# Moving the denominator sums of the bidirectional WKV conditioning between the Vector and GpSimd engines, with new step counts and prologue order

A Trainium2 kernel in raw Bass, reviewed for correctness before it was run.

## The reference

~~~python
import numpy as np
import jax
import jax.numpy as jnp
def _softmax(x, axis=-1):
    return jax.nn.softmax(x, axis=axis)
def _gelu(x):
    return jax.nn.gelu(x, approximate=True)
def _silu(x):
    return jax.nn.silu(x)
def _sigmoid(x):
    return jax.nn.sigmoid(x)
def _layernorm(x, axis=-1, eps=1e-05):
    m = jnp.mean(x, axis=axis, keepdims=True)
    v = jnp.var(x, axis=axis, keepdims=True)
    return (x - m) / jnp.sqrt(v + eps)
def _scatter_add(tgt, idx, src, axis=0):
    return tgt.at[idx].add(src)
def _segment_sum(src, seg, n):
    return jax.ops.segment_sum(src, seg, n)
kernel_name = 'mk_adaln_attn_ffn_d1_seqx_r8_47e517'
def setup_inputs(seed: int=0):
    np.random.seed(seed)
    _w = jnp.asarray
    def _rec_inputs():
        import jax
        import jax.numpy as jnp
        _rk = jax.random.key(seed)
        x = -0.000125 + 0.9999 * jax.random.normal(jax.random.fold_in(_rk, 1), (4, 256, 256), jnp.float32)
        _lenS = 256 - jax.random.randint(jax.random.fold_in(_rk, 7), (4,), 0, max(1, 256 // 4) + 1, jnp.int32)
        _lenS2 = 256 - jax.random.randint(jax.random.fold_in(_rk, 8), (4,), 0, max(1, 256 // 4) + 1, jnp.int32)
        fside_BxSxS_0 = -1.52775e-05 + 0.999936 * jax.random.normal(jax.random.fold_in(_rk, 11), (4, 256, 256), jnp.float32)
        cond_512 = -5.03954e-05 + 1.00559 * jax.random.normal(jax.random.fold_in(_rk, 12), (4, 64), jnp.float32)
        return (x, fside_BxSxS_0, cond_512)
    x, fside_BxSxS_0, cond_512 = _rec_inputs()
    def _L0_cond_setup():
        import jax, jax.numpy as jnp
        from jax import lax
        import numpy as np
        B, T, C, TD = (8, 256, 256, 64)
        def _bi_wkv(r, k, v, w, u, time_emb):
            tf = jax.nn.sigmoid(jnp.sum(time_emb, axis=-1))[:, None, None]
            decay = jnp.exp(-jnp.exp(w.astype(jnp.float32)))[None, :] * (0.5 + 0.5 * tf[:, :, 0])
            kf = k.astype(jnp.float32)
            vf = v.astype(jnp.float32)
            ek = jnp.exp(jnp.minimum(kf, 30.0))
            ekv = ek * vf
            def step(carry, x):
                a, b = carry
                ekv_t, ek_t = x
                a = a * decay + ekv_t
                b = b * decay + ek_t
                return ((a, b), (a, b))
            ekv_t = jnp.swapaxes(ekv, 0, 1)
            ek_t = jnp.swapaxes(ek, 0, 1)
            init = (jnp.zeros_like(decay), jnp.zeros_like(decay))
            _, (nf, df) = lax.scan(step, init, (ekv_t, ek_t))
            _, (nb, db) = lax.scan(step, init, (ekv_t, ek_t), reverse=True)
            nf = jnp.swapaxes(nf, 0, 1)
            df = jnp.swapaxes(df, 0, 1)
            nb = jnp.swapaxes(nb, 0, 1)
            db = jnp.swapaxes(db, 0, 1)
            euk = jnp.exp(jnp.minimum(u.astype(jnp.float32)[None, None, :] + kf, 30.0))
            num = nf + nb - ekv + euk * vf
            den = df + db - ek + euk
            base = jax.nn.sigmoid(r.astype(jnp.float32)) * (num / jnp.maximum(den, 1e-08))
            out = base * (0.8 + 0.2 * tf)
            return out.astype(r.dtype)
        key = jax.random.key(seed)
        ks = jax.random.split(key, 6)
        return {'r': jax.random.normal(ks[0], (B, T, C), dtype=jnp.float32), 'k': jax.random.normal(ks[1], (B, T, C), dtype=jnp.float32), 'v': jax.random.normal(ks[2], (B, T, C), dtype=jnp.float32), 'w': jax.random.normal(ks[3], (C,), dtype=jnp.float32), 'u': jax.random.normal(ks[4], (C,), dtype=jnp.float32), 'time_emb': jax.random.normal(ks[5], (B, TD), dtype=jnp.float32)}
    _L0_cond_all = _L0_cond_setup()
    _L0_cond_in = {k: v for k, v in _L0_cond_all.items() if k in ('w', 'u')}
    del _L0_cond_all
    def _L0_attn_setup():
        import jax, jax.numpy as jnp
        import numpy as np
        key = jax.random.key(seed)
        ks = jax.random.split(key, 5)
        B, S, D = (1, 512, 256)
        H, Dh = (16, 128)
        scale = 1.0 / np.sqrt(D).astype(np.float32)
        return {'x': jax.random.normal(ks[0], (B, S, D), dtype=jnp.float32), 'W_K': jax.random.normal(ks[1], (H, Dh, D), dtype=jnp.float32) * scale, 'W_Q': jax.random.normal(ks[2], (H, Dh, D), dtype=jnp.float32) * scale, 'W_V': jax.random.normal(ks[3], (H, Dh, D), dtype=jnp.float32) * scale, 'W_O': jax.random.normal(ks[4], (D, H * Dh), dtype=jnp.float32) * scale}
    _L0_attn_all = _L0_attn_setup()
    _L0_attn_in = {k: v for k, v in _L0_attn_all.items() if k in ('W_K', 'W_Q', 'W_V', 'W_O')}
    del _L0_attn_all
    def _L0_cond2_setup():
        import jax, jax.numpy as jnp
        from jax import lax
        import numpy as np
        B, T, C, TD = (8, 256, 256, 64)
        def _bi_wkv(r, k, v, w, u, time_emb):
            tf = jax.nn.sigmoid(jnp.sum(time_emb, axis=-1))[:, None, None]
            decay = jnp.exp(-jnp.exp(w.astype(jnp.float32)))[None, :] * (0.5 + 0.5 * tf[:, :, 0])
            kf = k.astype(jnp.float32)
            vf = v.astype(jnp.float32)
            ek = jnp.exp(jnp.minimum(kf, 30.0))
            ekv = ek * vf
            def step(carry, x):
                a, b = carry
                ekv_t, ek_t = x
                a = a * decay + ekv_t
                b = b * decay + ek_t
                return ((a, b), (a, b))
            ekv_t = jnp.swapaxes(ekv, 0, 1)
            ek_t = jnp.swapaxes(ek, 0, 1)
            init = (jnp.zeros_like(decay), jnp.zeros_like(decay))
            _, (nf, df) = lax.scan(step, init, (ekv_t, ek_t))
            _, (nb, db) = lax.scan(step, init, (ekv_t, ek_t), reverse=True)
            nf = jnp.swapaxes(nf, 0, 1)
            df = jnp.swapaxes(df, 0, 1)
            nb = jnp.swapaxes(nb, 0, 1)
            db = jnp.swapaxes(db, 0, 1)
            euk = jnp.exp(jnp.minimum(u.astype(jnp.float32)[None, None, :] + kf, 30.0))
            num = nf + nb - ekv + euk * vf
            den = df + db - ek + euk
            base = jax.nn.sigmoid(r.astype(jnp.float32)) * (num / jnp.maximum(den, 1e-08))
            out = base * (0.8 + 0.2 * tf)
            return out.astype(r.dtype)
        key = jax.random.key(seed)
        ks = jax.random.split(key, 6)
        return {'r': jax.random.normal(ks[0], (B, T, C), dtype=jnp.float32), 'k': jax.random.normal(ks[1], (B, T, C), dtype=jnp.float32), 'v': jax.random.normal(ks[2], (B, T, C), dtype=jnp.float32), 'w': jax.random.normal(ks[3], (C,), dtype=jnp.float32), 'u': jax.random.normal(ks[4], (C,), dtype=jnp.float32), 'time_emb': jax.random.normal(ks[5], (B, TD), dtype=jnp.float32)}
    _L0_cond2_all = _L0_cond2_setup()
    _L0_cond2_in = {k: v for k, v in _L0_cond2_all.items() if k in ('w', 'u')}
    del _L0_cond2_all
    def _L0_ffn_setup():
        import jax, jax.numpy as jnp
        import numpy as np
        B, S, D, E, TOPK = (4, 256, 256, 8, 2)
        key = jax.random.key(seed)
        k1, k2, k3 = jax.random.split(key, 3)
        x = jax.random.normal(k1, (B, S, D), dtype=jnp.float32)
        gate_w = jax.random.normal(k2, (E, D), dtype=jnp.float32) * 0.02
        expert_w = jax.random.normal(k3, (E, D, D), dtype=jnp.float32) / np.sqrt(D)
        expert_b = jnp.zeros((E, D), dtype=jnp.float32)
        return {'x': x, 'gate_w': gate_w, 'expert_w': expert_w, 'expert_b': expert_b}
    _L0_ffn_all = _L0_ffn_setup()
    _L0_ffn_in = {k: v for k, v in _L0_ffn_all.items() if k in ('gate_w', 'expert_w', 'expert_b')}
    del _L0_ffn_all
    return {'x': x, 'fside_BxSxS_0': fside_BxSxS_0, 'cond_512': cond_512, 'L0_cond_w': _L0_cond_in['w'], 'L0_cond_u': _L0_cond_in['u'], 'L0_attn_W_K': _L0_attn_in['W_K'], 'L0_attn_W_Q': _L0_attn_in['W_Q'], 'L0_attn_W_V': _L0_attn_in['W_V'], 'L0_attn_W_O': _L0_attn_in['W_O'], 'L0_cond2_w': _L0_cond2_in['w'], 'L0_cond2_u': _L0_cond2_in['u'], 'L0_ffn_gate_w': _L0_ffn_in['gate_w'], 'L0_ffn_expert_w': _L0_ffn_in['expert_w'], 'L0_ffn_expert_b': _L0_ffn_in['expert_b']}
def reference(x, fside_BxSxS_0, cond_512, L0_cond_w, L0_cond_u, L0_attn_W_K, L0_attn_W_Q, L0_attn_W_V, L0_attn_W_O, L0_cond2_w, L0_cond2_u, L0_ffn_gate_w, L0_ffn_expert_w, L0_ffn_expert_b):
    import jax
    import jax.numpy as jnp
    def _L0_cond_ref(r, k, v, w, u, time_emb):
        import jax, jax.numpy as jnp
        from jax import lax
        import numpy as np
        B, T, C, TD = (8, 256, 256, 64)
        def _bi_wkv(r, k, v, w, u, time_emb):
            tf = jax.nn.sigmoid(jnp.sum(time_emb, axis=-1))[:, None, None]
            decay = jnp.exp(-jnp.exp(w.astype(jnp.float32)))[None, :] * (0.5 + 0.5 * tf[:, :, 0])
            kf = k.astype(jnp.float32)
            vf = v.astype(jnp.float32)
            ek = jnp.exp(jnp.minimum(kf, 30.0))
            ekv = ek * vf
            def step(carry, x):
                a, b = carry
                ekv_t, ek_t = x
                a = a * decay + ekv_t
                b = b * decay + ek_t
                return ((a, b), (a, b))
            ekv_t = jnp.swapaxes(ekv, 0, 1)
            ek_t = jnp.swapaxes(ek, 0, 1)
            init = (jnp.zeros_like(decay), jnp.zeros_like(decay))
            _, (nf, df) = lax.scan(step, init, (ekv_t, ek_t))
            _, (nb, db) = lax.scan(step, init, (ekv_t, ek_t), reverse=True)
            nf = jnp.swapaxes(nf, 0, 1)
            df = jnp.swapaxes(df, 0, 1)
            nb = jnp.swapaxes(nb, 0, 1)
            db = jnp.swapaxes(db, 0, 1)
            euk = jnp.exp(jnp.minimum(u.astype(jnp.float32)[None, None, :] + kf, 30.0))
            num = nf + nb - ekv + euk * vf
            den = df + db - ek + euk
            base = jax.nn.sigmoid(r.astype(jnp.float32)) * (num / jnp.maximum(den, 1e-08))
            out = base * (0.8 + 0.2 * tf)
            return out.astype(r.dtype)
        return _bi_wkv(r, k, v, w, u, time_emb)
    def _L0_attn_ref(x, W_K, W_Q, W_V, W_O):
        import jax, jax.numpy as jnp
        import numpy as np
        b, pos, d_model = x.shape
        d_head = W_K.shape[1]
        k = jnp.einsum('ihd,bpd->biph', W_K, x)
        q = jnp.einsum('ihd,bpd->biph', W_Q, x)
        v = jnp.einsum('ihd,bpd->biph', W_V, x)
        scores = jnp.einsum('biph,biqh->biqp', k, q)
        mask = jnp.tril(jnp.ones((pos, pos), dtype=x.dtype))
        masked = scores * mask - jnp.float32(10000000000.0) * (1.0 - mask)
        attn = jax.nn.softmax(masked / jnp.sqrt(jnp.float32(d_head)), axis=-1)
        z = jnp.einsum('biqp,biph->biqh', attn, v)
        z_flat = jnp.transpose(z, (0, 2, 1, 3)).reshape(b, pos, -1)
        out = jnp.einsum('df,bqf->bqd', W_O, z_flat)
        return out
    def _L0_cond2_ref(r, k, v, w, u, time_emb):
        import jax, jax.numpy as jnp
        from jax import lax
        import numpy as np
        B, T, C, TD = (8, 256, 256, 64)
        def _bi_wkv(r, k, v, w, u, time_emb):
            tf = jax.nn.sigmoid(jnp.sum(time_emb, axis=-1))[:, None, None]
            decay = jnp.exp(-jnp.exp(w.astype(jnp.float32)))[None, :] * (0.5 + 0.5 * tf[:, :, 0])
            kf = k.astype(jnp.float32)
            vf = v.astype(jnp.float32)
            ek = jnp.exp(jnp.minimum(kf, 30.0))
            ekv = ek * vf
            def step(carry, x):
                a, b = carry
                ekv_t, ek_t = x
                a = a * decay + ekv_t
                b = b * decay + ek_t
                return ((a, b), (a, b))
            ekv_t = jnp.swapaxes(ekv, 0, 1)
            ek_t = jnp.swapaxes(ek, 0, 1)
            init = (jnp.zeros_like(decay), jnp.zeros_like(decay))
            _, (nf, df) = lax.scan(step, init, (ekv_t, ek_t))
            _, (nb, db) = lax.scan(step, init, (ekv_t, ek_t), reverse=True)
            nf = jnp.swapaxes(nf, 0, 1)
            df = jnp.swapaxes(df, 0, 1)
            nb = jnp.swapaxes(nb, 0, 1)
            db = jnp.swapaxes(db, 0, 1)
            euk = jnp.exp(jnp.minimum(u.astype(jnp.float32)[None, None, :] + kf, 30.0))
            num = nf + nb - ekv + euk * vf
            den = df + db - ek + euk
            base = jax.nn.sigmoid(r.astype(jnp.float32)) * (num / jnp.maximum(den, 1e-08))
            out = base * (0.8 + 0.2 * tf)
            return out.astype(r.dtype)
        return _bi_wkv(r, k, v, w, u, time_emb)
    def _L0_ffn_ref(x, gate_w, expert_w, expert_b):
        import jax, jax.numpy as jnp
        import numpy as np
        B, S, D, E, TOPK = (4, 256, 256, 8, 2)
        batch_shape = x.shape[:-1]
        xf = x.reshape(-1, x.shape[-1])
        T = xf.shape[0]
        logits = jnp.einsum('td,ed->te', xf, gate_w)
        top_w, top_i = jax.lax.top_k(logits, TOPK)
        top_w = jax.nn.softmax(top_w.astype(jnp.float32), axis=-1).astype(x.dtype)
        gates = jnp.zeros((T, logits.shape[-1]), dtype=x.dtype)
        gates = gates.at[jnp.arange(T)[:, None], top_i].set(top_w)
        y = jnp.einsum('td,edo->eto', xf, expert_w) + expert_b[:, None, :]
        out = jnp.einsum('te,eto->to', gates, y)
        return out.reshape(*batch_shape, -1)
    x = x + _L0_attn_ref(_L0_cond_ref(x, fside_BxSxS_0, fside_BxSxS_0, L0_cond_w, L0_cond_u, cond_512), L0_attn_W_K, L0_attn_W_Q, L0_attn_W_V, L0_attn_W_O)
    x = x + _L0_ffn_ref(_L0_cond2_ref(x, fside_BxSxS_0, fside_BxSxS_0, L0_cond2_w, L0_cond2_u, cond_512), L0_ffn_gate_w, L0_ffn_expert_w, L0_ffn_expert_b)
    return x
_drawn_inputs = setup_inputs
def setup_inputs(seed=0):
    import zlib
    import numpy as np
    out = dict(_drawn_inputs(seed))
    spreads = {'L0_ffn_expert_b': (0.0, 0.1)}
    factors = {}
    for name, (base, spread) in spreads.items():
        noise = np.random.default_rng([zlib.crc32(name.encode()), seed]).standard_normal(out[name].shape)
        drawn = base * np.exp(spread * noise) if base else spread * noise
        out[name] = jnp.asarray(drawn.astype(out[name].dtype))
    for name, factor in factors.items():
        out[name] = (out[name] * factor).astype(out[name].dtype)
    return out
~~~

## The kernel before

This version passed the check below.

Parts that the change does not touch are left out, as marked.

~~~python
import concourse.bass as bass
import concourse.mybir as mybir
from concourse.alu_op_type import AluOpType as ALU
ACT = mybir.ActivationFunctionType
AX = mybir.AxisListType
F32, F32R, F16 = mybir.dt.float32, mybir.dt.float32r, mybir.dt.float16
BF16, U32 = mybir.dt.bfloat16, mybir.dt.uint32
P = 128
B, T, C = 4, 256, 256
TD = 64
H, DH = 16, 128
E = 8
CB = C // P
N = B * T
PAIR = 2 * T
NPAIR = B // 2
GROUPS, GH = 4, 4
HEADS = NPAIR * GH
TB = PAIR // P
SLOT = CB * GH * DH
SLOT_Q, SLOT_K, SLOT_V, SLOT_O = range(4)
EXPERT_SLOTS = (SLOT_V, SLOT_Q, SLOT_K, SLOT_O)
SCALE = float(DH) ** -0.5
MASKED = -1e10
LIFT = 2.0 ** 15
PROJ_AHEAD = TB + 2
PROJ_GROUP = HEADS * 2 + NPAIR * TB
UNITS_GROUP = HEADS * 2
ZO_GROUP = HEADS + NPAIR * CB
COND1_DVE, COND1_ACT, COND1_POOL = 17, 4, 5
GATE_STEPS = 3 + 4 * TB
COND2_DVE, COND2_ACT, COND2_POOL = 17, 3, 5
def head_plan(group):
    proj, zo = 0, (1 + CB if group == "first" else 0)
    steps = []
    for p in range(NPAIR):
        for h in range(GH):
            last_pair = group == "last" and p == NPAIR - 1
            step = {"p": p, "h": h, "hd": p * GH + h}
            step["next_qk"] = not (last_pair and h == GH - 1)
            if step["next_qk"]:
                step["q"] = proj
                proj += 1
                step["k"] = proj
                proj += 1
            step["v"] = []
            chunks = ([[], [], [0, 1], [2, 3]] if group == "first" else [[0], [], [1], [2, 3]]) if p == 0 else [[], [], [0, 1], [2, 3]]
            if not last_pair:
                for t in chunks[h]:
                    step["v"].append((t, proj))
                    proj += 1
            step["o"] = []
            if h == 1 and not (group == "first" and p == 0):
                for c in range(CB):
                    step["o"].append((c, zo))
                    zo += 1
            step["prev"] = not (group == "first" and p == 0 and h == 0)
            step["prev_h"], step["prev_p"] = (h - 1) % GH, p if h else 1 - p
            step["prev_units"] = [2 * step["hd"] - 2, 2 * step["hd"] - 1] if step["prev"] else []
            step["z"] = zo
            zo += step["prev"]
            steps.append(step)
    return steps
FIRST, MIDDLE, LAST = head_plan("first"), head_plan("middle"), head_plan("last")
PROJ_TOTAL = PROJ_AHEAD + PROJ_GROUP * (GROUPS - 1) + max(s["k"] for s in LAST if s["next_qk"]) + 1
def zo_base(g):
    return ZO_GROUP * g - 1 - CB
ZO_UNITS = zo_base(GROUPS)
ZO_TOTAL = ZO_UNITS + 1
ZO_X0 = zo_base(GROUPS - 1) + LAST[GH + 1]["o"][-1][1] + 1
def proj_base(g):
    return PROJ_GROUP * g + PROJ_AHEAD
def proj_bank(i):
    return i % 3
def zo_bank(i):
    return (i + zo_base(0)) % 2
def last_event(plan, p, kind):
    return max(e for s in plan if s["p"] == p for _, e in s[kind])
def build(nc, ctx, ap):
    def sb(name, shape, dt):
        return ctx.enter_context(nc.sbuf_tensor(name, shape, dt))
    def sem(name):
        return ctx.enter_context(nc.semaphore(name))
# ... lines 84 to 96 left out
    tdec = sb("tdec", [P, B], F32)
    tout = sb("tout", [P, B], F32)
    ew = sb("ew", [P, 2, CB], F32)
    decay = sb("decay", [P, 2, CB, B], F32)
    tiles = sb("tiles", [P, 2, 7, CB, T], F32)
    ratio2 = sb("ratio2", [P, CB, N], F32)
    y2 = sb("y2", [P, CB, N], F32)
    y_hi = sb("y_hi", [P, CB, N], F32R)
    y_lo = sb("y_lo", [P, CB, N], F32R)
    raw = sb("raw", [P, 4, CB, GH * DH], F32)
    w_hi = sb("w_hi", [P, 4, CB, GH * DH], F32R)
    w_lo = sb("w_lo", [P, 4, CB, GH * DH], F32R)
    qk_hi = sb("qk_hi", [P, 2, 2, PAIR], F32R)
    qk_lo = sb("qk_lo", [P, 2, 2, PAIR], F32R)
    v_hi = sb("v_hi", [P, NPAIR, TB, GH * DH], F32R)
    v_lo = sb("v_lo", [P, NPAIR, TB, GH * DH], F32R)
    top = sb("top", [P, 2, 2], F32)
# ... lines 114 to 130 left out
    gates = sb("gates", [P, NPAIR, TB, E], F32)
    gatesT = tiles[0:E, 0, 2:2 + NPAIR].rearrange("e p c n -> e p (c n)")
    acc = fT[:, :, :].rearrange("p c (k o) -> p (c k) o", o=C)
    def ps(name, dt=F32):
        return ctx.enter_context(nc.psum_tensor(name, [P, 512 if dt == F32 else 1024], dt))
# ... lines 136 to 146 left out
    pre_dve, pre_act = sem("pre_dve"), sem("pre_act")
    c1_dve, c1_act, c1_pool = ([sem(f"c1_{n}{k}") for k in range(2)] for n in ("dve", "act", "pool"))
    c2_dve, c2_act, c2_pool = sem("c2_dve"), sem("c2_act"), sem("c2_pool")
    yhi_done, ylo_done = sem("yhi_done"), sem("ylo_done")
    whi_v, whi_qk, whi_o = sem("whi_v"), sem("whi_qk"), sem("whi_o")
    wlo_v, wlo_qk, wlo_o = sem("wlo_v"), sem("wlo_qk"), sem("wlo_o")
# ... lines 153 to 186 left out
            sp.wait_ge(expert_read, (k // TB) * 4 * TB + 3 * TB + k % TB + 1)
            sp.dma_start(ap["out"][k * P:(k + 1) * P, :], acc[:, k, :]).then_inc(stored, 16)
        sp.wait_ge(stored, 16 * NPAIR * TB)
    EK, EUK, EKV, DF, DB, NF, NB = range(7)
    VCOPY = tiles[:, 1, 6]
    def keys(b):
        return fT[:, :, bass.ds(b * T, T)] if not isinstance(b, int) else fT[:, :, b * T:(b + 1) * T]
    def cols(t, b):
        return t[:, :, bass.ds(b * T, T)] if not isinstance(b, int) else t[:, :, b * T:(b + 1) * T]
    def col(t, b):
        return t[:, bass.ds(b, 1)] if not isinstance(b, int) else t[:, b:b + 1]
    def dec(w, c, b):
        d = decay[:, w, c]
        return (d[:, bass.ds(b, 1)] if not isinstance(b, int) else d[:, b:b + 1]).to_broadcast([P, T])
    def steps_of(b, w):
        if w == 0:
            k = b % 2
            n = b // 2
            return (lambda i: tiles[:, k, i]), (c1_dve[k], c1_act[k], c1_pool[k]), (n * COND1_DVE, n * COND1_ACT, n * COND1_POOL)
        return (lambda i: tiles[:, 0, i]), (c2_dve, c2_act, c2_pool), (b * COND2_DVE, b * COND2_ACT, b * COND2_POOL)
    def cond_dve(dve, b, w):
        tile, (done, act, pool), (d0, a0, p0) = steps_of(b, w)
        f = keys(b)
        if w == 0 and b >= 2:
            dve.wait_ge(done, d0)
            dve.wait_ge(act, a0)
            dve.wait_ge(pool, p0)
            dve.wait_ge(yhi_done, b - 1)
            dve.wait_ge(ylo_done, b - 1)
        if w == 1:
            dve.wait_ge(c1_dve[0], 2 * COND1_DVE)
            dve.wait_ge(c1_dve[1], 2 * COND1_DVE)
            dve.wait_ge(yhi_done, B)
            dve.wait_ge(ylo_done, B)
            if not isinstance(b, int) or b > 0:
                dve.wait_ge(done, d0)
                dve.wait_ge(pool, p0)
        if w == 0:
            dve.wait_ge(in_f0 if b < 2 else in_f1, 16)
        dve.tensor_scalar(tile(EK), f, 30.0, None, ALU.min).then_inc(done, 1)
        for c in range(CB):
            dve.tensor_scalar(tile(EUK)[:, c], f[:, c], wu[:, 2 * w + 1, c:c + 1], 30.0, ALU.add, ALU.min).then_inc(done, 1)
        yield
        dve.wait_ge(act, a0 + 1)
        for c in range(CB):
            dve.tensor_tensor_scan(tile(DF)[:, c], dec(w, c, b), tile(EK)[:, c], 0.0, ALU.mult, ALU.add).then_inc(done, 1)
        for c in range(CB):
            dve.tensor_tensor_scan(tile(DB)[:, c][:, ::-1], dec(w, c, b), tile(EK)[:, c][:, ::-1], 0.0, ALU.mult, ALU.add).then_inc(done, 1)
        yield
        dve.wait_ge(pool, p0 + 1)
        for c in range(CB):
            dve.tensor_tensor_scan(tile(NF)[:, c], dec(w, c, b), tile(EKV)[:, c], 0.0, ALU.mult, ALU.add).then_inc(done, 1)
        for c in range(CB):
            dve.tensor_tensor_scan(tile(NB)[:, c][:, ::-1], dec(w, c, b), tile(EKV)[:, c][:, ::-1], 0.0, ALU.mult, ALU.add).then_inc(done, 1)
        yield
        dve.wait_ge(done, d0 + 7)
        dve.tensor_tensor(tile(DF), tile(DF), tile(DB), ALU.add).then_inc(done, 1)
        dve.wait_ge(pool, p0 + 2)
        dve.wait_ge(done, d0 + 12)
        dve.tensor_tensor(tile(DF), tile(DF), tile(EUK), ALU.add).then_inc(done, 1)
        yield
        if w == 0:
            dve.wait_ge(act, a0 + 4)
            dve.wait_ge(done, d0 + 13)
            dve.scalar_tensor_tensor(tile(DF), tile(DF), 1e-8, tile(EK), ALU.max, ALU.mult).then_inc(done, 1)
            dve.wait_ge(done, d0 + 14)
            dve.reciprocal(tile(DB)[:, 0], tile(DF)[:, 0]).then_inc(done, 1)
            yield
            dve.reciprocal(tile(DB)[:, 1], tile(DF)[:, 1]).then_inc(done, 1)
            yield
            dve.wait_ge(pool, p0 + 5)
            dve.wait_ge(done, d0 + 16)
            dve.scalar_tensor_tensor(tile(NB), tile(NF), col(tout, b), tile(DB), ALU.mult, ALU.mult).then_inc(done, 1)
            yield
        else:
            dve.wait_ge(done, d0 + 13)
            dve.tensor_scalar(tile(DF), tile(DF), 1e-8, None, ALU.max).then_inc(done, 1)
            dve.wait_ge(done, d0 + 14)
            dve.reciprocal(tile(DB)[:, 0], tile(DF)[:, 0]).then_inc(done, 1)
            yield
            dve.reciprocal(tile(DB)[:, 1], tile(DF)[:, 1]).then_inc(done, 1)
            yield
            dve.wait_ge(pool, p0 + 5)
            dve.wait_ge(done, d0 + 16)
            dve.scalar_tensor_tensor(cols(ratio2, b), tile(NF), col(tout, b), tile(DB), ALU.mult, ALU.mult).then_inc(done, 1)
            yield
    def cond_act(act, b, w):
        tile, (dve, done, pool), (d0, a0, p0) = steps_of(b, w)
        act.wait_ge(dve, d0 + 1)
        act.activation(tile(EK), tile(EK), ACT.Exp).then_inc(done, 1)
        if w == 1:
            act.activation(VCOPY, keys(b), ACT.Copy).then_inc(done, 1)
        act.wait_ge(dve, d0 + 3)
        act.activation(tile(EUK), tile(EUK), ACT.Exp).then_inc(done, 1)
        yield
        if w == 0:
            act.wait_ge(in_x0 if b < 2 else in_x1, 16)
            act.wait_ge(dve, d0 + 7)
            act.wait_ge(pool, p0 + 2)
            act.activation(tile(EK), cols(xT, b), ACT.Exp, scale=-1.0).then_inc(done, 1)
            act.wait_ge(done, a0 + 3)
            act.activation(tile(EK), tile(EK), ACT.Copy, bias=1.0).then_inc(done, 1)
            yield
            act.wait_ge(dve, d0 + COND1_DVE)
            act.activation(cols(y_hi, b), tile(NB), ACT.Copy).then_inc(yhi_done, 1)
            yield
    def cond_pool(pool, b, w):
        tile, (dve, act, done), (d0, a0, p0) = steps_of(b, w)
        f = keys(b) if w == 0 else VCOPY
        if w == 1:
            pool.wait_ge(act, a0 + 2)
        pool.wait_ge(act, a0 + 1)
        pool.tensor_tensor(tile(EKV), tile(EK), f, ALU.mult).then_inc(done, 1)
        pool.wait_ge(act, a0 + 2 + w)
        pool.tensor_tensor(tile(EUK), tile(EUK), tile(EK), ALU.subtract).then_inc(done, 1)
        yield
        pool.wait_ge(dve, d0 + 11)
        pool.tensor_tensor(tile(NF), tile(NF), tile(NB), ALU.add).then_inc(done, 1)
        pool.wait_ge(done, p0 + 2)
        pool.tensor_tensor(tile(EKV), tile(EUK), f, ALU.mult).then_inc(done, 1)
        pool.wait_ge(done, p0 + 4)
        pool.tensor_tensor(tile(NF), tile(NF), tile(EKV), ALU.add).then_inc(done, 1)
        yield
        if w == 0:
            pool.wait_ge(yhi_done, b + 1)
            pool.tensor_tensor(cols(y_lo, b), tile(NB), cols(y_hi, b).bitcast(F32), ALU.subtract).then_inc(ylo_done, 1)
            yield
    def weights_of(kind, h=None):
        if kind == "qk":
            return lambda t: t[:, SLOT_Q:SLOT_K + 1, :, h * DH:(h + 1) * DH]
        return lambda t: t[:, SLOT_V if kind == "v" else SLOT_O]
    @block.gpsimd
    def _(pool):
        pool.memset(identf[:], 0.0).then_inc(const_step, 1)
        pool.memset(ident16[:], 0.0).then_inc(const_step, 1)
        pool.memset(identb[:], 0.0).then_inc(const_step, 1)
        pool.memset(negmask[:], 0.0).then_inc(const_step, 1)
        pool.wait_ge(const_step, 4)
        for m in (identf, ident16, identb):
            pool.affine_select(out=m[:], in_=m[:], compare_op=ALU.not_equal, fill=1.0, base=0,
                               pattern=[[-1, P]], channel_multiplier=1).then_inc(consts, 1)
        pool.affine_select(out=negmask[:], in_=negmask[:], compare_op=ALU.is_ge, fill=MASKED, base=0,
                           pattern=[[-1, P]], channel_multiplier=1).then_inc(consts, 1)
        pool.memset(pT[:, :, :, 0:P].bitcast(F32), 0.0).then_inc(consts, 1)
        for e in range(E):
            pool.memset(iota[:, e:e + 1], float(e)).then_inc(consts, 1)
        def refill(kind, g, h=None):
            view = weights_of(kind, h)
            hi, lo = {"v": (whi_v, wlo_v), "qk": (whi_qk, wlo_qk), "o": (whi_o, wlo_o)}[kind]
            pool.wait_ge(hi, (g * GH + h if kind == "qk" else g) + 1)
            pool.tensor_tensor(view(w_lo), view(raw), view(w_hi).bitcast(F32), ALU.subtract).then_inc(lo, 1)
        c = [cond_pool(pool, b, 0) for b in range(B)]
        next(c[0])
        next(c[1])
        next(c[0])
        refill("v", 0)
        next(c[0])
        next(c[1])
        refill("qk", 0, 0)
        next(c[1])
        for h in range(1, GH):
            refill("qk", 0, h)
        def group(g):
            if isinstance(g, int) and g == 0:
                for b in (2, 3, 2, 2, 3, 3):
                    next(c[b])
            else:
                for _ in cond_pool(pool, g, 1):
                    pass
            refill("o", g)
            refill("v", g + 1)
            refill("qk", g + 1, 0)
            refill("qk", g + 1, 1)
            if isinstance(g, int) and g == 0:
                for _ in cond_pool(pool, 0, 1):
                    pass
            refill("qk", g + 1, 2)
            refill("qk", g + 1, 3)
# ... lines 365 to 369 left out
    def _(act):
# ... lines 371 to 376 left out
        def refill(kind, g, h=None, freed=None):
            view = weights_of(kind, h)
            landed, hi = {"v": (raw_v, whi_v), "qk": (raw_qk, whi_qk), "o": (raw_o, whi_o)}[kind]
            act.wait_ge(landed, g * 16 + 16)
            if freed is not None:
                act.wait_ge(*freed)
            act.activation(view(w_hi), view(raw), ACT.Copy).then_inc(hi, 1)
        def project_hi(out, i, bank):
            act.wait_ge(projected, i + 1)
            act.activation(out, psA[bank][:], ACT.Copy).then_inc(proj_hi, 1)
        c = [cond_act(act, b, 0) for b in range(B)]
        next(c[0])
        next(c[1])
        refill("v", 0)
        next(c[0])
        refill("qk", 0, 0)
        next(c[1])
        for h in range(1, GH):
            refill("qk", 0, h)
        next(c[0])
        refill("o", 0)
        next(c[1])
        for t in range(TB):
            project_hi(v_hi[:, 0, t], t, proj_bank(t))
        for j in range(2):
            project_hi(qk_hi[:, 0, j], TB + j, proj_bank(TB + j))
        def transposed_copy(g, k):
            act.wait_ge(transposed, g * UNITS_GROUP + k + 1)
            act.activation(pT[:, k % 2, :, P:4 * P], psT[:, 0:6 * P].rearrange("p (a n) -> p a n", a=2),
                           ACT.Copy).then_inc(pT_ready, 1)
        def z_high(h, i, bank):
            act.wait_ge(zo_done, i + 1)
            act.activation(z_hi[:, h], psZ[bank][:], ACT.Copy, scale=1.0 / LIFT).then_inc(z_hi_done, 1)
        def group(g, plan, extra):
            for s in plan:
                hd, par = s["hd"], (s["hd"] + 1) % 2
                if s["prev"]:
                    transposed_copy(g, s["prev_units"][0])
                act.wait_ge(ntopped, g * HEADS + hd + 1)
                for k in (0, 1):
                    act.activation(prob[:, k, 0:P], psS[k][:, 0:P], ACT.Exp, scale=SCALE,
# ... lines 418 to 420 left out
                if s["next_qk"]:
                    project_hi(qk_hi[:, par, 0], proj_base(g) + s["q"], proj_bank(s["q"]))
                if s["next_qk"]:
                    project_hi(qk_hi[:, par, 1], proj_base(g) + s["k"], proj_bank(s["k"]))
                if s["prev"]:
                    transposed_copy(g, s["prev_units"][1])
# ... lines 427 to 433 left out
                for t, i in s["v"]:
                    project_hi(v_hi[:, 1 - s["p"], t], proj_base(g) + i, proj_bank(i))
                if s["h"]:
                    z()
                for f in extra.get((s["p"], s["h"], "c"), ()):
                    f()
        def extras(g, plan):
            first = isinstance(g, int) and g == 0
            c2 = cond_act(act, g, 1)
            out = {
                (1, 0, "a"): [lambda: refill("v", g + 1, freed=(projected, proj_base(g) + last_event(plan, 0, "v") + 1))],
                (1, 0, "c"): [lambda: refill("qk", g + 1, 0, (projected, proj_base(g) + plan[3]["k"] + 1))],
                (1, 1, "a"): [lambda: refill("qk", g + 1, 1, (projected, proj_base(g) + plan[4]["k"] + 1))],
                (1, 2, "a"): [lambda: refill("qk", g + 1, 2, (projected, proj_base(g) + plan[5]["k"] + 1))],
                (1, 3, "a"): [lambda: refill("qk", g + 1, 3, (projected, proj_base(g) + plan[6]["k"] + 1))],
            }
            if first:
                out[(0, 0, "a")] = [lambda: next(c[2]), lambda: next(c[3])]
                out[(0, 0, "c")] = [lambda: next(c[2])]
                out[(0, 1, "a")] = [lambda: next(c[3])]
                out[(0, 1, "c")] = [lambda: next(c[2])]
                out[(0, 2, "c")] = [lambda: next(c[3])]
                out[(1, 0, "a")].append(lambda: next(c2))
            else:
                out[(0, 0, "a")] = [lambda: next(c2)]
                out[(0, 2, "a")] = [lambda: refill("o", g, freed=(zo_done, zo_base(g) + MIDDLE[1]["o"][-1][1] + 1))]
            if plan is LAST:
                out[(1, 1, "c")] = [lambda: y2_sigmoid(0), lambda: y2_sigmoid(1)]
                out[(1, 2, "c")] = [lambda: y2_hi(0), lambda: y2_hi(1)]
            return out
        def y2_sigmoid(b):
            act.wait_ge(zo_read, ZO_X0 if b < 2 else ZO_TOTAL + CB)
            act.activation(cols(y2, b), cols(xT, b), ACT.Sigmoid).then_inc(sigmoid2, 1)
        def y2_hi(b):
            act.wait_ge(y2_done, b + 1)
            act.wait_ge(projected, proj_base(GROUPS - 1) + LAST[2]["k"] + 1 if b < 2 else PROJ_TOTAL)
            act.activation(cols(y_hi, b), cols(y2, b), ACT.Copy).then_inc(y2hi_done, 1)
        group(0, FIRST, extras(0, FIRST))
        with act.Fori(1, GROUPS - 1) as g:
# ... lines 473 to 498 left out
    def _(dve):
        dve.wait_ge(in_small, 32)
        dve.tensor_reduce(tsum[:], temb[:], AX.X, ALU.add).then_inc(pre_dve, 1)
        dve.wait_ge(pre_act, 3)
        dve.tensor_scalar(tf[:], tf[:], 1.0, None, ALU.add).then_inc(pre_dve, 1)
        dve.wait_ge(pre_dve, 2)
        dve.reciprocal(tf[:], tf[:]).then_inc(pre_dve, 1)
        dve.wait_ge(pre_dve, 3)
        dve.tensor_scalar(tdec[:], tf[:], 0.5, 0.5, ALU.mult, ALU.add).then_inc(pre_dve, 1)
        dve.tensor_scalar(tout[:], tf[:], 0.2, 0.8, ALU.mult, ALU.add).then_inc(pre_dve, 1)
        dve.wait_ge(pre_dve, 5)
        for w in range(2):
            for c in range(CB):
                dve.tensor_scalar(decay[:, w, c], tdec[:], ew[:, w, c:c + 1], None, ALU.mult).then_inc(pre_dve, 1)
        dve.wait_ge(pre_dve, 9)
        def project_lo(out, hi, i, bank):
            dve.wait_ge(proj_hi, i + 1)
            dve.tensor_tensor(out, psA[bank][:], hi.bitcast(F32), ALU.subtract).then_inc(proj_lo, 1)
        c = [cond_dve(dve, b, 0) for b in range(B)]
        for b in (0, 1, 0, 1, 0, 0, 0, 0, 0, 1, 1, 1, 1, 1):
            next(c[b])
        for t in range(TB):
            project_lo(v_lo[:, 0, t], v_hi[:, 0, t], t, proj_bank(t))
        for j in range(2):
            project_lo(qk_lo[:, 0, j], qk_hi[:, 0, j], TB + j, proj_bank(TB + j))
        def maxima(g, hd):
            for k in (0, 1):
                dve.wait_ge(scored, g * UNITS_GROUP + 2 * hd + k + 1)
                dve.tensor_reduce(top[:, k, 0:1], psS[k][:, 0:P], AX.X, ALU.max).then_inc(topped, 1)
                dve.tensor_reduce(top[:, k, 1:2], psS[k][:, 2 * P:4 * P], AX.X, ALU.max).then_inc(topped, 1)
            dve.wait_ge(topped, 4 * (g * HEADS + hd + 1))
            dve.tensor_scalar(ntop[:], top[:], -SCALE, None, ALU.mult).then_inc(ntopped, 1)
        def sums(g, hd):
            dve.wait_ge(exped, 2 * (g * HEADS + hd + 1))
            dve.tensor_scalar(ssmall[:], ssum[:], 1.0 / LIFT, None, ALU.mult).then_inc(summed, 1)
        def reciprocals(g, hd):
            dve.wait_ge(summed, g * HEADS + hd + 1)
            dve.reciprocal(rsum[:], ssmall[:]).then_inc(recipd, 1)
        ROWS = ((slice(0, P), 0), (slice(P, 3 * P), 1))
        def high_part(g, hd, k):
            if k == 0:
                dve.wait_ge(recipd, g * HEADS + hd + 1)
            if not (isinstance(g, int) and g == 0 and hd == 0):
                dve.wait_ge(transposed, g * UNITS_GROUP + 2 * hd + k - 1)
            for c, q in ROWS:
                dve.tensor_scalar(prob16[:, k, 0, c], prob[:, k, c], rsum[:, k, q:q + 1], None, ALU.mult).then_inc(halved_hi, 1)
        def low_part(g, hd, k):
            dve.wait_ge(halved_hi, 2 * (g * UNITS_GROUP + 2 * hd + k) + 2)
            for c, q in ROWS:
                dve.scalar_tensor_tensor(prob16[:, k, 1, c], prob[:, k, c], rsum[:, k, q:q + 1], prob16[:, k, 0, c],
                                         ALU.mult, ALU.subtract).then_inc(halved, 1)
        def add_output(p, c, i, bank):
            dve.wait_ge(zo_done, i + 1)
            dve.wait_ge(zo_read, i)
            x = xT[:, c, p * PAIR:(p + 1) * PAIR]
            dve.tensor_tensor(x, psZ[bank][:], x, ALU.add).then_inc(zo_read, 1)
        def z_low(h, n, bank):
            dve.wait_ge(z_hi_done, n)
            dve.scalar_tensor_tensor(z_lo[:, h], psZ[bank][:], 1.0 / LIFT, z_hi[:, h].bitcast(F32),
                                     ALU.mult, ALU.subtract).then_inc(zo_read, 1)
        def group(g, plan, extra):
            for s in plan:
                hd, par = s["hd"], (s["hd"] + 1) % 2
                maxima(g, hd)
                if hd > 1:
                    z_low((hd - 2) % GH, g * HEADS + hd - 1, zo_bank(plan[hd - 1]["z"]))
                elif not (isinstance(g, int) and g == 0):
                    z_low((hd - 2) % GH, g * HEADS + hd - 1, zo_bank(plan[hd - 1]["z"] if hd else -1))
                for f in extra.get((s["p"], s["h"], "m"), ()):
                    f()
                if s["next_qk"]:
                    project_lo(qk_lo[:, par, 0], qk_hi[:, par, 0], proj_base(g) + s["q"], proj_bank(s["q"]))
                sums(g, hd)
                if s["next_qk"]:
                    project_lo(qk_lo[:, par, 1], qk_hi[:, par, 1], proj_base(g) + s["k"], proj_bank(s["k"]))
                reciprocals(g, hd)
                high_part(g, hd, 0)
                high_part(g, hd, 1)
                low_part(g, hd, 0)
                low_part(g, hd, 1)
                outputs = [lambda c=c, i=i: add_output(1 - s["p"], c, zo_base(g) + i, zo_bank(i)) for c, i in s["o"]]
                for f in outputs[:1] + extra.get((s["p"], s["h"], "a"), []) + outputs[1:]:
                    f()
                for t, i in s["v"]:
                    project_lo(v_lo[:, 1 - s["p"], t], v_hi[:, 1 - s["p"], t], proj_base(g) + i, proj_bank(i))
                for f in extra.get((s["p"], s["h"], "c"), ()):
                    f()
        def extras(g, plan):
            c2 = cond_dve(dve, g, 1)
            n2 = lambda: next(c2)
            if isinstance(g, int) and g == 0:
                n0, n1 = lambda: next(c[2]), lambda: next(c[3])
                out = {(0, 0, "m"): [n0, n1], (0, 0, "a"): [n0, n0], (0, 0, "c"): [n0, n1],
                       (0, 1, "m"): [n0], (0, 1, "a"): [n0, n0], (0, 1, "c"): [n1, n1],
                       (0, 2, "m"): [n1], (0, 2, "a"): [n1, n1],
                       (1, 0, "m"): [n2], (1, 1, "m"): [n2], (1, 1, "a"): [n2], (1, 1, "c"): [n2],
                       (1, 2, "m"): [n2], (1, 3, "m"): [n2], (1, 3, "c"): [n2]}
            else:
                out = {(0, 0, "m"): [n2], (0, 1, "m"): [n2], (0, 2, "m"): [n2], (0, 3, "m"): [n2],
                       (1, 0, "m"): [n2], (1, 1, "m"): [n2], (1, 1, "a"): [n2]}
            if plan is LAST:
                out[(1, 2, "a")] = [lambda: y2_product(0), lambda: y2_product(1)]
                out[(1, 3, "a")] = [lambda: y2_lo(0), lambda: y2_lo(1)]
            return out
        def y2_product(b):
            dve.wait_ge(sigmoid2, b + 1)
            dve.wait_ge(c2_dve, (b + 1) * COND2_DVE)
            dve.tensor_tensor(cols(y2, b), cols(y2, b), cols(ratio2, b), ALU.mult).then_inc(y2_done, 1)
        def y2_lo(b):
            dve.wait_ge(y2hi_done, b + 1)
            dve.tensor_tensor(cols(y_lo, b), cols(y2, b), cols(y_hi, b).bitcast(F32), ALU.subtract).then_inc(y2lo_done, 1)
        group(0, FIRST, extras(0, FIRST))
        with dve.Fori(1, GROUPS - 1) as g:
            group(g, MIDDLE, extras(g, MIDDLE))
        group(GROUPS - 1, LAST, extras(GROUPS - 1, LAST))
        z_low(GH - 2, GROUPS * HEADS - 1, zo_bank(-1))
        def gate(p):
# ... lines 616 to 627 left out
            for t in range(TB):
                step(dve.max_index(besti[:, t], best[:, t], logit[:, t]))
            step(dve.tensor_tensor(gap[:], best[:, :, 1], best[:, :, 0], ALU.subtract))
            dve.wait_ge(gate_step, n[0])
            step(dve.tensor_copy(bestf[:], besti[:]))
            dve.wait_ge(gate_soft, 2 * p + 2)
            dve.wait_ge(gate_step, n[0])
            for t in range(TB):
                step(dve.tensor_scalar(gates[:, p, t], iota[:], bestf[:, t, 0:1], gw1[:, t:t + 1], ALU.is_equal, ALU.mult))
                step(dve.tensor_scalar(gsec[:, t], iota[:], bestf[:, t, 1:2], gw2[:, t:t + 1], ALU.is_equal, ALU.mult))
            dve.wait_ge(gate_step, n[0])
            dve.tensor_tensor(gates[:, p], gates[:, p], gsec[:], ALU.add).then_inc(gates_done, 1)
        def add_experts(j):
            p, slot, t = j // (4 * TB), j // TB % 4, j % TB
# ... lines 642 to 646 left out
            for e in range(2):
                if e:
                    dve.wait_ge(expert_half, j + 1)
                ins = dve.scalar_tensor_tensor(a, psE[j % 4][:, e * C:(e + 1) * C], gates[:, p, t, 2 * slot + e:2 * slot + e + 1],
                                               a, ALU.mult, ALU.add)
                ins.then_inc(expert_read if e else expert_half, 1)
        gate(0)
        z_low(GH - 1, GROUPS * HEADS, zo_bank(ZO_GROUP))
        work = {1: [lambda c=c: add_output(1, c, ZO_TOTAL + c, zo_bank(ZO_GROUP + 1 + c)) for c in range(CB)],
                3: [lambda: y2_product(2), lambda: y2_product(3)],
                6: [lambda: y2_lo(2), lambda: y2_lo(3)], 10: [lambda: gate(1)]}
        for j in range(8 * TB):
            add_experts(j)
# ... lines 660 to 662 left out
    def _(pe):
        def three(out, pairs, start=True, stop=True):
            n = len(pairs)
            for k, ((ah, al), (bh, bl)) in enumerate(pairs):
                pe.matmul(out, ah, bh, start=start and k == 0, stop=False)
                pe.matmul(out, ah, bl, start=False, stop=False)
                ins = pe.matmul(out, al, bh, start=False, stop=stop and k == n - 1)
            return ins
        def both(hi, lo, *index):
            return hi[index], lo[index]
        def bank_free(i):
            if not (isinstance(i, int) and i < 3):
                pe.wait_ge(proj_lo, i - 2)
        def project_qk(j, h, p, i, bank):
            bank_free(i)
            three(psA[bank][:], [(both(w_hi, w_lo, slice(None), SLOT_Q + j, c, slice(h * DH, (h + 1) * DH)),
                                  both(y_hi, y_lo, slice(None), c, slice(p * PAIR, (p + 1) * PAIR)))
                                 for c in range(CB)]).then_inc(projected, 1)
        def project_v(t, p, i, bank):
            bank_free(i)
            k = p * PAIR + t * P
            three(psA[bank][:], [(both(y_hi, y_lo, slice(None), c, slice(k, k + P)),
                                  both(w_hi, w_lo, slice(None), SLOT_V, c)) for c in range(CB)]).then_inc(projected, 1)
        def scores(g, k, par):
            b = k % 2
            if not (isinstance(g, int) and g * UNITS_GROUP + k < 2):
                pe.wait_ge(exped, g * UNITS_GROUP + k - 1)
            for q in range(2):
# ... lines 691 to 697 left out
        def transposes(g, k):
            u = k % 2
            pe.wait_ge(halved, 2 * (g * UNITS_GROUP + k + 1))
            if not (isinstance(g, int) and g * UNITS_GROUP + k < 1):
                pe.wait_ge(pT_ready, g * UNITS_GROUP + k)
            for part in range(2):
# ... lines 704 to 707 left out
        def zo_free(i):
            if not (isinstance(i, int) and i < 2):
                pe.wait_ge(zo_read, i - 1)
        def values(n, h, p, i, bank):
            zo_free(i)
            for b in range(2):
                pe.wait_ge(pT_ready, n + b + 1)
                ins = three(psZ[bank][:, b * T:(b + 1) * T],
                            [(both(v_hi, v_lo, slice(None), p, 2 * b + kb, slice(h * DH, (h + 1) * DH)),
                              (pT[:, b, 0, (1 - kb) * T:(2 - kb) * T], pT[:, b, 1, (1 - kb) * T:(2 - kb) * T]))
                             for kb in range(2)])
# ... lines 719 to 727 left out
        for t in range(TB):
            pe.wait_ge(yhi_done, t // 2 + 1)
            pe.wait_ge(ylo_done, t // 2 + 1)
            project_v(t, 0, t, proj_bank(t))
        pe.wait_ge(wlo_qk, 1)
        for j in range(2):
            project_qk(j, 0, 0, TB + j, proj_bank(TB + j))
        pe.wait_ge(consts, 5 + E)
        def group(g, plan):
            for s in plan:
# ... lines 738 to 741 left out
                elif isinstance(g, int) and g == 0:
                    pe.wait_ge(proj_lo, PROJ_AHEAD)
                else:
                    pe.wait_ge(proj_lo, proj_base(g) - PROJ_GROUP + MIDDLE[-1]["k"] + 1)
                nh, np_ = (h + 1) % GH, (p if h < GH - 1 else 1 - p)
                ng = g if s["hd"] < HEADS - 1 else g + 1
                for k in units:
                    scores(g, k, par)
                if s["prev"]:
                    transposes(g, s["prev_units"][0])
                if s["next_qk"]:
                    pe.wait_ge(wlo_qk, ng * GH + nh + 1)
                    if isinstance(g, int) and g == 0 and p == 0 and h == GH - 1:
                        pe.wait_ge(yhi_done, 4)
                        pe.wait_ge(ylo_done, 4)
                    project_qk(0, nh, np_, proj_base(g) + s["q"], proj_bank(s["q"]))
                if s["next_qk"]:
                    project_qk(1, nh, np_, proj_base(g) + s["k"], proj_bank(s["k"]))
                if s["prev"]:
                    transposes(g, s["prev_units"][1])
                if not s["next_qk"]:
                    logits(0)
                for c, i in s["o"]:
                    pe.wait_ge(wlo_o, g + (1 if p == 1 else 0))
                    output(c, zo_base(g) + i, zo_bank(i))
                def z():
# ... lines 768 to 772 left out
                for t, i in s["v"]:
                    if isinstance(g, int) and g == 0 and p == 0:
                        pe.wait_ge(yhi_done, 3 + t // 2)
                        pe.wait_ge(ylo_done, 3 + t // 2)
                    pe.wait_ge(wlo_v, g + 1 + p)
                    project_v(t, 1 - p, proj_base(g) + i, proj_bank(i))
                if h:
                    z()
# ... lines 781 to 882 left out
def kernel(**inputs):
# ... lines 884 to 889 left out
    aps = {n: nc.dram_tensor("in_" + n, a.shape, F32, kind="ExternalInput").ap() for n, a in arrays.items()}
    aps["out"] = nc.dram_tensor("out", (N, C), F32, kind="ExternalOutput").ap()
# ... lines 892 to 896 left out
~~~

## The change

The change takes load off the Vector engine. For batches 2 and 3 of the first conditioning pass, and for all of the second pass, GpSimd now does the two denominator adds (forward plus backward, then the u term). In the prologue, the low half of y for batch 1 moves from GpSimd to the Vector engine. ScalarE copies the first two V projections before it waits for batch 1. Step totals, semaphore offsets and the interleaving tables are rewritten to match.

~~~diff
--- before.py
+++ after.py
@@ -26,11 +26,11 @@
 PROJ_AHEAD = TB + 2
 PROJ_GROUP = HEADS * 2 + NPAIR * TB
 UNITS_GROUP = HEADS * 2
 ZO_GROUP = HEADS + NPAIR * CB
-COND1_DVE, COND1_ACT, COND1_POOL = 17, 4, 5
+COND1_DVE, COND1_ACT, COND1_POOL = (17, 15), 4, (5, 7)
 GATE_STEPS = 3 + 4 * TB
-COND2_DVE, COND2_ACT, COND2_POOL = 17, 3, 5
+COND2_DVE, COND2_ACT, COND2_POOL = 15, 3, 7
 def head_plan(group):
     proj, zo = 0, (1 + CB if group == "first" else 0)
     steps = []
     for p in range(NPAIR):
@@ -201,10 +201,12 @@
     def steps_of(b, w):
         if w == 0:
             k = b % 2
             n = b // 2
-            return (lambda i: tiles[:, k, i]), (c1_dve[k], c1_act[k], c1_pool[k]), (n * COND1_DVE, n * COND1_ACT, n * COND1_POOL)
+            return (lambda i: tiles[:, k, i]), (c1_dve[k], c1_act[k], c1_pool[k]), (n * COND1_DVE[0], n * COND1_ACT, n * COND1_POOL[0])
         return (lambda i: tiles[:, 0, i]), (c2_dve, c2_act, c2_pool), (b * COND2_DVE, b * COND2_ACT, b * COND2_POOL)
+    def sum_on_pool(b, w):
+        return w == 1 or b >= 2
     def cond_dve(dve, b, w):
         tile, (done, act, pool), (d0, a0, p0) = steps_of(b, w)
         f = keys(b)
         if w == 0 and b >= 2:
@@ -213,10 +215,10 @@
             dve.wait_ge(pool, p0)
             dve.wait_ge(yhi_done, b - 1)
             dve.wait_ge(ylo_done, b - 1)
         if w == 1:
-            dve.wait_ge(c1_dve[0], 2 * COND1_DVE)
-            dve.wait_ge(c1_dve[1], 2 * COND1_DVE)
+            dve.wait_ge(c1_dve[0], sum(COND1_DVE))
+            dve.wait_ge(c1_dve[1], sum(COND1_DVE))
             dve.wait_ge(yhi_done, B)
             dve.wait_ge(ylo_done, B)
             if not isinstance(b, int) or b > 0:
                 dve.wait_ge(done, d0)
@@ -238,39 +240,35 @@
             dve.tensor_tensor_scan(tile(NF)[:, c], dec(w, c, b), tile(EKV)[:, c], 0.0, ALU.mult, ALU.add).then_inc(done, 1)
         for c in range(CB):
             dve.tensor_tensor_scan(tile(NB)[:, c][:, ::-1], dec(w, c, b), tile(EKV)[:, c][:, ::-1], 0.0, ALU.mult, ALU.add).then_inc(done, 1)
         yield
-        dve.wait_ge(done, d0 + 7)
-        dve.tensor_tensor(tile(DF), tile(DF), tile(DB), ALU.add).then_inc(done, 1)
-        dve.wait_ge(pool, p0 + 2)
-        dve.wait_ge(done, d0 + 12)
-        dve.tensor_tensor(tile(DF), tile(DF), tile(EUK), ALU.add).then_inc(done, 1)
-        yield
+        n = d0 + 11
+        if not sum_on_pool(b, w):
+            dve.wait_ge(done, d0 + 7)
+            dve.tensor_tensor(tile(DF), tile(DF), tile(DB), ALU.add).then_inc(done, 1)
+            dve.wait_ge(pool, p0 + 2)
+            dve.wait_ge(done, d0 + 12)
+            dve.tensor_tensor(tile(DF), tile(DF), tile(EUK), ALU.add).then_inc(done, 1)
+            yield
+            n += 2
+            dve.wait_ge(done, n)
+        else:
+            dve.wait_ge(pool, p0 + 4)
         if w == 0:
             dve.wait_ge(act, a0 + 4)
-            dve.wait_ge(done, d0 + 13)
             dve.scalar_tensor_tensor(tile(DF), tile(DF), 1e-8, tile(EK), ALU.max, ALU.mult).then_inc(done, 1)
-            dve.wait_ge(done, d0 + 14)
-            dve.reciprocal(tile(DB)[:, 0], tile(DF)[:, 0]).then_inc(done, 1)
-            yield
-            dve.reciprocal(tile(DB)[:, 1], tile(DF)[:, 1]).then_inc(done, 1)
-            yield
-            dve.wait_ge(pool, p0 + 5)
-            dve.wait_ge(done, d0 + 16)
-            dve.scalar_tensor_tensor(tile(NB), tile(NF), col(tout, b), tile(DB), ALU.mult, ALU.mult).then_inc(done, 1)
-            yield
         else:
-            dve.wait_ge(done, d0 + 13)
             dve.tensor_scalar(tile(DF), tile(DF), 1e-8, None, ALU.max).then_inc(done, 1)
-            dve.wait_ge(done, d0 + 14)
-            dve.reciprocal(tile(DB)[:, 0], tile(DF)[:, 0]).then_inc(done, 1)
-            yield
-            dve.reciprocal(tile(DB)[:, 1], tile(DF)[:, 1]).then_inc(done, 1)
-            yield
-            dve.wait_ge(pool, p0 + 5)
-            dve.wait_ge(done, d0 + 16)
-            dve.scalar_tensor_tensor(cols(ratio2, b), tile(NF), col(tout, b), tile(DB), ALU.mult, ALU.mult).then_inc(done, 1)
-            yield
+        dve.wait_ge(done, n + 1)
+        dve.reciprocal(tile(DB)[:, 0], tile(DF)[:, 0]).then_inc(done, 1)
+        yield
+        dve.reciprocal(tile(DB)[:, 1], tile(DF)[:, 1]).then_inc(done, 1)
+        yield
+        dve.wait_ge(pool, p0 + (7 if sum_on_pool(b, w) else 5))
+        dve.wait_ge(done, n + 3)
+        y = tile(NB) if w == 0 else cols(ratio2, b)
+        dve.scalar_tensor_tensor(y, tile(NF), col(tout, b), tile(DB), ALU.mult, ALU.mult).then_inc(done, 1)
+        yield
     def cond_act(act, b, w):
         tile, (dve, done, pool), (d0, a0, p0) = steps_of(b, w)
         act.wait_ge(dve, d0 + 1)
         act.activation(tile(EK), tile(EK), ACT.Exp).then_inc(done, 1)
@@ -286,9 +284,9 @@
             act.activation(tile(EK), cols(xT, b), ACT.Exp, scale=-1.0).then_inc(done, 1)
             act.wait_ge(done, a0 + 3)
             act.activation(tile(EK), tile(EK), ACT.Copy, bias=1.0).then_inc(done, 1)
             yield
-            act.wait_ge(dve, d0 + COND1_DVE)
+            act.wait_ge(dve, d0 + COND1_DVE[b // 2])
             act.activation(cols(y_hi, b), tile(NB), ACT.Copy).then_inc(yhi_done, 1)
             yield
     def cond_pool(pool, b, w):
         tile, (dve, act, done), (d0, a0, p0) = steps_of(b, w)
@@ -299,16 +297,25 @@
         pool.tensor_tensor(tile(EKV), tile(EK), f, ALU.mult).then_inc(done, 1)
         pool.wait_ge(act, a0 + 2 + w)
         pool.tensor_tensor(tile(EUK), tile(EUK), tile(EK), ALU.subtract).then_inc(done, 1)
         yield
+        n = p0 + 2
+        if sum_on_pool(b, w):
+            pool.wait_ge(dve, d0 + 7)
+            pool.tensor_tensor(tile(DF), tile(DF), tile(DB), ALU.add).then_inc(done, 1)
+            pool.wait_ge(done, n + 1)
+            pool.tensor_tensor(tile(DF), tile(DF), tile(EUK), ALU.add).then_inc(done, 1)
+            n += 2
         pool.wait_ge(dve, d0 + 11)
         pool.tensor_tensor(tile(NF), tile(NF), tile(NB), ALU.add).then_inc(done, 1)
         pool.wait_ge(done, p0 + 2)
         pool.tensor_tensor(tile(EKV), tile(EUK), f, ALU.mult).then_inc(done, 1)
-        pool.wait_ge(done, p0 + 4)
+        pool.wait_ge(done, n + 2)
         pool.tensor_tensor(tile(NF), tile(NF), tile(EKV), ALU.add).then_inc(done, 1)
         yield
         if w == 0:
+            if b == 1:
+                return
             pool.wait_ge(yhi_done, b + 1)
             pool.tensor_tensor(cols(y_lo, b), tile(NB), cols(y_hi, b).bitcast(F32), ALU.subtract).then_inc(ylo_done, 1)
             yield
     def weights_of(kind, h=None):
@@ -342,9 +349,8 @@
         refill("v", 0)
         next(c[0])
         next(c[1])
         refill("qk", 0, 0)
-        next(c[1])
         for h in range(1, GH):
             refill("qk", 0, h)
         def group(g):
             if isinstance(g, int) and g == 0:
@@ -394,10 +400,12 @@
         for h in range(1, GH):
             refill("qk", 0, h)
         next(c[0])
         refill("o", 0)
+        for t in range(2):
+            project_hi(v_hi[:, 0, t], t, proj_bank(t))
         next(c[1])
-        for t in range(TB):
+        for t in range(2, TB):
             project_hi(v_hi[:, 0, t], t, proj_bank(t))
         for j in range(2):
             project_hi(qk_hi[:, 0, j], TB + j, proj_bank(TB + j))
         def transposed_copy(g, k):
@@ -516,8 +524,11 @@
             dve.tensor_tensor(out, psA[bank][:], hi.bitcast(F32), ALU.subtract).then_inc(proj_lo, 1)
         c = [cond_dve(dve, b, 0) for b in range(B)]
         for b in (0, 1, 0, 1, 0, 0, 0, 0, 0, 1, 1, 1, 1, 1):
             next(c[b])
+        dve.wait_ge(ylo_done, 1)
+        dve.wait_ge(yhi_done, 2)
+        dve.tensor_tensor(cols(y_lo, 1), tiles[:, 1, NB], cols(y_hi, 1).bitcast(F32), ALU.subtract).then_inc(ylo_done, 1)
         for t in range(TB):
             project_lo(v_lo[:, 0, t], v_hi[:, 0, t], t, proj_bank(t))
         for j in range(2):
             project_lo(qk_lo[:, 0, j], qk_hi[:, 0, j], TB + j, proj_bank(TB + j))
@@ -587,15 +598,15 @@
             c2 = cond_dve(dve, g, 1)
             n2 = lambda: next(c2)
             if isinstance(g, int) and g == 0:
                 n0, n1 = lambda: next(c[2]), lambda: next(c[3])
-                out = {(0, 0, "m"): [n0, n1], (0, 0, "a"): [n0, n0], (0, 0, "c"): [n0, n1],
-                       (0, 1, "m"): [n0], (0, 1, "a"): [n0, n0], (0, 1, "c"): [n1, n1],
+                out = {(0, 0, "m"): [n0, n1], (0, 0, "a"): [n0, n0], (0, 0, "c"): [n1],
+                       (0, 1, "m"): [n0], (0, 1, "a"): [n0, n0], (0, 1, "c"): [n1],
                        (0, 2, "m"): [n1], (0, 2, "a"): [n1, n1],
-                       (1, 0, "m"): [n2], (1, 1, "m"): [n2], (1, 1, "a"): [n2], (1, 1, "c"): [n2],
+                       (1, 0, "m"): [n2], (1, 1, "m"): [n2], (1, 1, "a"): [n2],
                        (1, 2, "m"): [n2], (1, 3, "m"): [n2], (1, 3, "c"): [n2]}
             else:
-                out = {(0, 0, "m"): [n2], (0, 1, "m"): [n2], (0, 2, "m"): [n2], (0, 3, "m"): [n2],
+                out = {(0, 0, "m"): [n2], (0, 1, "m"): [n2], (0, 2, "m"): [n2],
                        (1, 0, "m"): [n2], (1, 1, "m"): [n2], (1, 1, "a"): [n2]}
             if plan is LAST:
                 out[(1, 2, "a")] = [lambda: y2_product(0), lambda: y2_product(1)]
                 out[(1, 3, "a")] = [lambda: y2_lo(0), lambda: y2_lo(1)]
~~~

## The check

The check is the build for the chip, then a run in the instruction-level simulator with its race detector on. The run must end, and the outputs must be finite and agree with the reference within bounds. The ways it can end:

A. it passes
B. a data race: two accesses to the same memory (SBUF, PSUM or DRAM) that nothing orders, a PSUM bank conflict among them
C. a semaphore race: a wait that different increments can meet, or an increment or clear that is not ordered with a wait and can change what the wait sees
D. deadlock or hang: instructions wait on each other for ever, whether the build finds the cycle, the simulator stops, or the run times out
E. NaN or inf turns up in an output or on the way
F. wrong values: finite, but they differ from the reference by more than the check allows
G. a read of memory that was never written or still holds another tile's data, or an access out of bounds
H. the build refuses the kernel: no space, an operand or instruction that the hardware rules do not allow, or a check of the builder such as low-precision accumulation
I. the chip stops the program with an error

## The review, before the run

**Step counts.**
- On the Vector engine, batches 0 and 1 still make 3 + 4 + 4 + 2 + 1 + 2 + 1 = 17 increments. Batches 2 and 3 and the second pass make 15.
- GpSimd makes 5 increments, or 7 with the adds.
- `steps_of` offsets b≥2 by 17, 4 and 5, which are exactly the totals of the first trip.
- ScalarE's `d0 + COND1_DVE[b // 2]` gives 17 or 32, and `sum(COND1_DVE)` is 32 on both `c1_dve` semaphores.
- The second pass uses b*15 and b*7, and `y2_product` uses (b+1)*15. No stale wait is visible.

**Generator trips.** A batch with sums on GpSimd yields 6 times instead of 7.
- Group 0 calls n0 1+2+1+2 = 6 times, n1 1+1+1+1+2 = 6, and n2 6.
- The other groups call n2 6 times.
- The prologue list has seven zeros and seven ones for the unchanged 7-yield batches.
- GpSimd never resumes `c[1]` a third time, so the `return` for b == 1 is harmless.

**DF, DB and EUK across engines.**
- GpSimd's first add waits for `d0 + 7`, after both DF and both DB scans.
- Its second add waits for `n + 1` = p0+3, which also covers the EUK subtraction at p0+2.
- The Vector engine waits for `p0 + 4` before rewriting DF, so GpSimd's read of DB is over before the reciprocals overwrite DB.

**NF, NB and EKV.**
- NF+NB waits for `d0 + 11` and becomes p0+5. EKV becomes p0+6.
- The last add waits for `n + 2` = p0+6, and the final product waits for p0+7.
- For batches 0 and 1, n stays p0+2, giving the old p0+4 and p0+5.
- On the Vector side, `n + 1` and `n + 3` are 14 and 16 (old path) or 12 and 14 (new path). Each covers the producer just issued.

**Reuse.** The next second-pass trip waits for `done` ≥ d0 and `pool` ≥ p0, which are full totals. `VCOPY` shares storage with NB of tile 1. It is written only after the Vector step that waited for `ylo_done` ≥ 4.

**`ylo_done` with two producers.** This place deserves the least trust.
- The Vector engine increments it only after `dve.wait_ge(ylo_done, 1)`, so value 1 is GpSimd's batch 0 and value 2 is the Vector engine's batch 1.
- GpSimd's batch 2 increment waits for `yhi_done` ≥ 3. That needs `c1_dve[0]` = 32, reached on the Vector engine after batch 3's first step has waited for `ylo_done` ≥ 2. The increments are totally ordered.
- The new subtraction waits for `yhi_done` ≥ 2. This covers both y_hi of batch 1 and the NB that ScalarE had already waited for.
- Batch 3 overwrites NB only after `ylo_done` ≥ 2.
- The fp32 inputs and float32r output match the existing `y2_lo` on this engine.

**Prologue deadlock.** ScalarE now needs `projected` 1 and 2 before y_hi of batch 1. TensorE's t = 0 and 1 need `yhi_done` and `ylo_done` ≥ 1 and banks 0 and 1, with no `proj_lo` wait. The Vector engine finishes both batches before it blocks. t = 3 needs `proj_lo` ≥ 1, which comes after y_lo of batch 1. There is no cycle.

**Group 0 deadlock.**
- The Vector engine at (0,2,"m") now needs `c1_pool[1]` ≥ 9. GpSimd gets there only after y_lo of batch 2, which needs ScalarE's (0,1,"c").
- That needs `c1_dve[0]` = 32 from the Vector engine's (0,1,"a"), which is earlier in its program, and TensorE's values for head 0. Neither depends on Vector step (0,2).
- At (1,2,"m") it waits for GpSimd's p0+4, behind the refill of qk(1,1) from ScalarE's (1,1,"a"). The old (1,1,"a") wait already needed that refill.
- In later groups GpSimd's only new external wait is `d0 + 7`, weaker than the `d0 + 11` it already had.

**Rest.** The operands and order of the sums are unchanged. `sum_on_pool` short-circuits on w == 1, so a loop register is never compared. `n += 2` on an expression should rebind it. Omitted lines might use the tuple constants, though nothing shown suggests it.

Chances: A 89%, B 3%, C 2%, D 3%, E 0.5%, F 1%, G 0.5%, H 1%, I 0%.

Forecast: A

## The result

The version passed the check.

## Which parts matter

Each of these was run through the same check:

- the change without its part at lines 520 to 597 (from `for t in range(TB):`) of the kernel before: was refused by the build ("StopIteration:  /   line 506, in build: @block.vector /   line 618, in _: group(0, FIRST, extras(0, FIRST))")

## Why

The version passed, and the moved arithmetic is held in order by counts that agree on every engine.

**Step tables against the generators.** This is the one place a run with a part left out bears on.
- With the denominator adds on GpSimd, `cond_dve` skips the block that holds its own `yield`, so it yields six times instead of seven.
- The new tables call `n0`, `n1` and `n2` six times each in group 0, and `n2` six times in the other groups.
- The old group 0 table calls `n0` 1+2+1+1+2 = 7 times. The seventh call is the second one at `(0, 1, "a")`, and `c[2]` then has no step left.
- The run that kept the old lines ended in `StopIteration` under `group(0, FIRST, extras(0, FIRST))`, as this count predicts.
- One call too few would raise no `StopIteration`. The last product would never be issued and its waiters would starve (not run).

**DF between the two engines.**
- GpSimd starts the sum after `pool.wait_ge(dve, d0 + 7)`: three preparatory steps plus four DF and DB scans.
- Its increments are EKV at p0+1, EUK at p0+2, DF+DB at p0+3 and DF+EUK at p0+4.
- The Vector engine waits with `dve.wait_ge(pool, p0 + 4)` before it rewrites DF, and it rewrites DB only after that.
- Stopping at p0+3 would let the clamp and GpSimd's second add touch DF unordered (not run).

**The later GpSimd steps.**
- With `n` = p0+4, NF+NB is p0+5 and EKV is p0+6. `pool.wait_ge(done, n + 2)` therefore covers both before the last add.
- The old constant p0+4 would have passed right after the DF adds, leaving no wait between the writes of NF and EKV and that last add (not run).
- The Vector engine's last wait on GpSimd is for p0+7, or p0+5 for batches 0 and 1.

**Totals across trips.**
- The first trip on each first-pass semaphore makes 17 Vector and 5 GpSimd increments. The second makes 15 and 7.
- `steps_of` offsets b ≥ 2 by the first trip's totals only. The final Vector value is `sum(COND1_DVE)` = 32, and ScalarE's `d0 + COND1_DVE[b // 2]` gives 17 or 32.
- Leaving 2*17 = 34 in the second-pass gate would have waited for a value never reached (not run).

**`ylo_done` with two producers.**
- `dve.wait_ge(ylo_done, 1)` puts batch 0's increment from GpSimd before batch 1's from the Vector engine.
- GpSimd's batch 2 increment needs `yhi_done` ≥ 3. That rests on `c1_dve[0]` = 32, which the Vector engine reaches at `(0, 1, "a")`, after batch 3's first step waited for `ylo_done` ≥ 2 at `(0, 0, "m")`.
- Without the wait for 1, the first two increments would still be ordered, through TensorE's wait for `ylo_done` ≥ 1, `projected` and `yhi_done` (not run).

**Prologue order on ScalarE.** The two early `project_hi` calls need only TensorE's t = 0 and 1. Those wait for batch 0's halves of y and use banks 0 and 1 for the first time, so nothing in the lines shown circles back to batch 1.

**What stays open.** The run with a part left out also lacked the Vector engine's `y_lo` subtraction, but it stopped in Python first. It therefore shows nothing about that subtraction or about the semaphore. No run removes a single wait, so which waits are strictly needed is not shown. The lines left out were exercised only through the full pass.

## On a chip

The simulator pass leaves speed open: the GpSimd page puts two-input elementwise work there at about half the Vector engine's rate, and the SBUF page says a Vector instruction with two SBUF inputs contends with GpSimd reads of SBUF. Nothing shown is a run on a chip, so neither the gain from the move nor the result on silicon is established.

## The review in hindsight

The forecast of a pass was right. Two steps decided it. One was counting yields against calls: "Group 0 calls n0 1+2+1+2 = 6 times, n1 1+1+1+1+2 = 6, and n2 6." The build refusal with the old tables confirms that the calls may not exceed the yields. The other was renumbering GpSimd's increments through p0+7 and checking each wait against them.

The review also closed the semaphore with two producers, by ordering its increments through `dve.wait_ge(ylo_done, 1)` and batch 3's first step. That chain holds in the code, though no run isolates it.

One small gap: the review counted the calls but did not say how the two kinds of miscount differ. An excess call stops the build in Python. A missing call leaves out a step and would only show later. Stating this would have shown that a build without `StopIteration` does not rule out a missing call.

The remark that `n += 2` on an expression "should rebind it" was left as an expectation. The pass shows that the build accepts it, and the counts fit a plain rebinding.

## What to carry to other kernels

When work moves between engines in a kernel cut into generator steps, count the yields of every variant against the calls in every schedule table. In the run shown, one surplus call was enough to stop the build. Then renumber each increment on both engines and recheck every wait against the new numbers, with per-trip totals where trips differ. Off TensorE, keep a wait or an explicit drain between dependent instructions even on one engine: the Vector engine page reports stale reads without a semaphore.
